# A change to a kernel

A Trainium2 kernel in Tile. Each change is traced through the code before it is run; then its result is given, and at the end why.

## The kernel

This version passes the check below.

~~~python
import math
from contextlib import ExitStack
import concourse.bass as bass
import concourse.tile as tile
from concourse import mybir
from concourse.masks import make_identity
from concourse._compat import with_exitstack
FP = mybir.dt.float32
AF = mybir.ActivationFunctionType
ALU = mybir.AluOpType
AX = mybir.AxisListType
P = 128
LN_EPS = 1e-5
MASKED = -1e9
UNIT = -MASKED
@with_exitstack
def kernel_body(
    ctx: ExitStack,
    tc: tile.TileContext,
    x: bass.AP,
    enc: bass.AP,
    mask: bass.AP,
    wq_w: bass.AP,
    wq_b: bass.AP,
    wk_w: bass.AP,
    wk_b: bass.AP,
    wv_w: bass.AP,
    wv_b: bass.AP,
    wo_w: bass.AP,
    wo_b: bass.AP,
    wf_re: bass.AP,
    wf_im: bass.AP,
    ffn_b: bass.AP,
    dft_cos: bass.AP,
    dft_sin: bass.AP,
    out: bass.AP,
):
    nc = tc.nc
    B, S, D = x.shape
    K = enc.shape[1]
    DH = 32
    H = D // DH
    NC = D // P
    NR = P // DH
    HH = H // 2
    TG = 4
    GQ = TG * P
    assert K == P and S % GQ == 0 and NC == 4 and NR == 4
    SCALE = 1.0 / math.sqrt(DH)
    const = ctx.enter_context(tc.tile_pool(name="const", bufs=1))
    big = ctx.enter_context(tc.tile_pool(name="big", bufs=1))
    work = ctx.enter_context(tc.tile_pool(name="work", bufs=2))
    small = ctx.enter_context(tc.tile_pool(name="small", bufs=4))
    ps_sc = ctx.enter_context(
        tc.tile_pool(name="ps_sc", bufs=2, space=bass.MemoryType.PSUM)
    )
    ps_tp = ctx.enter_context(
        tc.tile_pool(name="ps_tp", bufs=2, space=bass.MemoryType.PSUM)
    )
    ps_mm = ctx.enter_context(
        tc.tile_pool(name="ps_mm", bufs=2, space=bass.MemoryType.PSUM)
    )
    HD = D // 2
    HC = NC // 2
    def big_tile(tag, bufs, name):
        return big.tile([P, NC, D], FP, tag=tag, bufs=bufs, name=name)
    def chunks(rows):
        return rows.rearrange("(c p) n -> p c n", p=P)
    def const_tile(shape, name):
        return const.tile(shape, FP, tag=name, name=name)
    ident = const_tile([P, P], "ident")
    make_identity(nc, ident)
    ctx.enter_context(tc.manual_schedule())
    flip = const_tile([P, P], "flip")
    nc.vector.tensor_copy(flip, ident[:, P - 1 :: -1])
    power = const_tile([P, TG], "power")
    nc.vector.memset(power, -0.5)
    ngroups = B * S // GQ
    last = ngroups - 1
    def place(i):
        return divmod(i * GQ, S)
    rows, groups, masks = {}, {}, {}
    def load_rows(i):
        b, q0 = place(i)
        rows[i] = []
        for t in range(TG):
            xt = work.tile([P, D], FP, tag="rows", bufs=TG, name=f"rows_{i}_{t}")
            nc.sync.dma_start(xt, x[b, q0 + t * P : q0 + (t + 1) * P, :])
            rows[i].append(xt)
    def load_residual(i):
        b, q0 = place(i)
        xs = groups[i] = big_tile("x", 2, f"x_{i}")
        for t in range(TG):
            nc.sync.dma_start(xs[:, t, :], x[b, q0 + t * P : q0 + (t + 1) * P, :])
    def load_mask(i):
        b, q0 = place(i)
        mt = masks[i] = work.tile([P, TG, K], FP, tag="mask", name=f"mask_{i}")
        nc.sync.dma_start(
            mt, mask[b, 0, q0 : q0 + GQ, :].rearrange("(t p) k -> p t k", p=P)
        )
    bk = const_tile([P, NC], "bk")
    bq = const_tile([P, NC], "bq")
    wk = big_tile("qT", 2, "wk")
    wv = big_tile("qT", 2, "wv")
    wq = const_tile([P, NC, D], "wq")
    nc.scalar.dma_start(wk[:, :HC, :], chunks(wk_w[:HD, :]))
    enc_sb = []
    for b in range(B):
        e = work.tile([P, D], FP, tag="norm", bufs=3, name=f"enc_{b}")
        nc.sync.dma_start(e, enc[b])
        enc_sb.append(e)
    nc.sync.dma_start(wk[:, HC:, :], chunks(wk_w[HD:, :]))
    nc.scalar.dma_start(bk, wk_b.rearrange("(c p) -> p c", p=P))
    nc.scalar.dma_start(bq, wq_b.rearrange("(c p) -> p c", p=P))
    nc.scalar.dma_start(wq, chunks(wq_w))
    load_rows(0)
    load_mask(0)
    load_rows(1)
    nc.sync.dma_start(wv, chunks(wv_w))
    bv = const_tile([P, D], "bv")
    nc.sync.dma_start(bv, wv_b.partition_broadcast(P))
    wr = big_tile("x", 2, "wr")
    wi = big_tile("x", 2, "wi")
    row0 = const_tile([1, 2, D], "row0")
    nc.sync.dma_start(row0[:, 0, :], wf_re[0:1, :])
    nc.sync.dma_start(row0[:, 1, :], wf_im[0:1, :])
    nc.sync.dma_start(wr[:, :HC, :], chunks(wf_re[1 : HD + 1, :]))
    nc.sync.dma_start(wr[:, HC:, :], chunks(wf_re[HD:, :]))
    nc.sync.dma_start(wi[:, :HC, :], chunks(wf_im[1 : HD + 1, :]))
    nc.sync.dma_start(wi[:, HC:, :], chunks(wf_im[HD:, :]))
    dft = big_tile("pt", 6, "dft")
    nc.sync.dma_start(dft[:, :HC, :], chunks(dft_cos[HD:, :]))
    nc.sync.dma_start(dft[:, HC:, :], chunks(dft_sin[HD:, :]))
    wo = const_tile([P, NC, D], "wo")
    nc.sync.dma_start(wo, chunks(wo_w))
    bo = const_tile([P, D], "bo")
    nc.sync.dma_start(bo, wo_b.partition_broadcast(P))
    bf = const_tile([P, D], "bf")
    nc.sync.dma_start(bf, ffn_b.partition_broadcast(P))
    def transpose_rows(dst, src, name, eng):
        ps = ps_tp.tile([P, NC, P], FP, tag="tp", name=f"tp_{name}")
        for c in range(NC):
            nc.tensor.transpose(ps[:, c, :], src[:, c * P : (c + 1) * P], ident)
        if eng is nc.scalar:
            nc.scalar.copy(dst, ps)
        else:
            eng.tensor_copy(dst, ps)
    def chain(name, lhs, rhs, width=D):
        ps = ps_mm.tile([P, D], FP, tag="mm", name=name)
        for c in range(NC):
            nc.tensor.matmul(
                ps[:, :width], lhs(c), rhs(c), start=(c == 0), stop=(c == NC - 1)
            )
        return ps[:, :width]
    def statistics(xt, mv, name):
        st = small.tile([P, 6], FP, tag="st", name=f"st_{name}")
        nc.vector.bn_stats(st, xt)
        nc.vector.bn_aggr(mv, st)
    def inverse_deviations(rstd, var):
        nc.gpsimd.tensor_scalar(rstd, var, LN_EPS, None, ALU.add)
        nc.gpsimd.tensor_tensor(rstd, rstd, power[:, : rstd.shape[1]], ALU.pow)
    def normalize(dst, src, mv, rstd):
        nc.vector.tensor_scalar(
            dst, src, mv[:, 0:1], rstd, ALU.subtract, ALU.mult
        )
    rels, stats, xnTs, qTs = {}, {}, {}, {}
    def relative(i, t, eng):
        xt = rows[i][t]
        d = work.tile([P, D], FP, tag="rel", bufs=4, name=f"rel_{i}_{t}")
        eng.tensor_scalar(d, xt, xt[:, 0:1], None, ALU.subtract)
        rels.setdefault(i, []).append(d)
    def query_statistics(i, first, end):
        if first == 0:
            mv = small.tile([P, TG, 2], FP, tag="mv", name=f"mv_{i}")
            rstd = small.tile([P, TG], FP, tag="rstd", name=f"rstd_{i}")
            stats[i] = mv, rstd
        mv, rstd = stats[i]
        for t in range(first, end):
            statistics(rels[i][t], mv[:, t, :], f"a{i}_{t}")
        if i == 0:
            inverse_deviations(rstd[:, first:end], mv[:, first:end, 1])
        elif end == TG:
            inverse_deviations(rstd, mv[:, :, 1])
    def query_norm(i, t):
        mv, rstd = stats[i]
        normalize(rels[i][t], rels[i][t], mv[:, t, :], rstd[:, t : t + 1])
    def query_transposes(i, t):
        if t == 0:
            xnTs[i] = big_tile("xnT", 1, f"xnT_{i}")
        transpose_rows(
            xnTs[i][:, :, t * P : (t + 1) * P], rels[i][t], f"a{i}_{t}", nc.scalar
        )
    class Queries:
        def __init__(self, i, g):
            self.i, self.g = i, g
        def pe(self):
            i, g = self.i, self.g
            if g == 0:
                qTs[i] = big_tile("qT", 2, f"qT_{i}")
            self.ps = chain(
                f"q_{i}_{g}",
                lambda c: wq[:, c, g * P : (g + 1) * P],
                lambda c: xnTs[i][:, c, :],
            )
        def evict(self):
            nc.scalar.activation(
                qTs[self.i][:, self.g, :],
                self.ps,
                AF.Identity,
                bias=bq[:, self.g : self.g + 1],
            )
        on_vector = False
    weights = {}
    def scores(i, t):
        b = place(i)[0]
        sc = [
            ps_sc.tile([P, 2, NC, K], FP, tag="sc", name=f"sc_{i}_{t}_{hf}")
            for hf in range(2)
        ]
        for g in range(NC):
            for r in range(NR):
                rows = slice(r * DH, (r + 1) * DH)
                nc.tensor.matmul(
                    sc[r // 2][:, r % 2, g, :],
                    qTs[i][rows, g, t * P : (t + 1) * P],
                    kT[rows, g, b * K : (b + 1) * K],
                    start=True,
                    stop=True,
                )
        return sc
    class Softmax:
        def __init__(self, i, t, hf, sc):
            self.n = f"{i}_{t}_{hf}"
            self.sc = sc
            self.mrow = masks[i][:, t, :].unsqueeze(1).to_broadcast([P, HH, K])
        def masked(self):
            self.w = work.tile([P, HH, K], FP, tag="w", bufs=5, name=f"w_{self.n}")
            nc.vector.tensor_tensor(
                self.w, self.sc.rearrange("p r g k -> p (r g) k"), self.mrow, ALU.mult
            )
        def maxima(self):
            w = self.w
            nc.vector.scalar_tensor_tensor(w, w, 0.0, w, ALU.is_equal, ALU.subtract)
            self.nmax = small.tile([P, HH], FP, tag="nmax", name=f"nmax_{self.n}")
            nc.vector.tensor_reduce(self.nmax, w, AX.X, ALU.min)
            nc.vector.tensor_scalar(self.nmax, self.nmax, UNIT, None, ALU.mult)
        def exponentials(self):
            w = self.w
            self.den = small.tile([P, HH], FP, tag="den", name=f"den_{self.n}")
            for h in range(HH):
                nc.scalar.activation(
                    w[:, h, :],
                    w[:, h, :],
                    AF.Exp,
                    bias=self.nmax[:, h : h + 1],
                    scale=-UNIT,
                    accum_out=self.den[:, h : h + 1],
                )
        def divided(self):
            w = self.w
            rden = small.tile([P, HH], FP, tag="rden", name=f"rden_{self.n}")
            nc.vector.reciprocal(rden, self.den)
            nc.gpsimd.tensor_tensor(
                w, w, rden.unsqueeze(2).to_broadcast([P, HH, K]), ALU.mult
            )
    pts = {}
    def transposed_weights(i, t, first, end):
        if t == 0 and first == 0:
            pts[i] = [big_tile("pt", 6, f"pt_{i}_{g}") for g in range(NC)]
        ws = weights[i, t]
        for g in range(first, end):
            ps = ps_tp.tile([P, NR, P], FP, tag="tp", name=f"tpw_{i}_{t}_{g}")
            for r in range(NR):
                nc.tensor.transpose(
                    ps[:, r, :], ws[r // 2].w[:, (r % 2) * NC + g, :], ident
                )
            nc.scalar.copy(pts[i][g][:, :, t * P : (t + 1) * P], ps)
    cTs = {}
    def context(i, first, end):
        b = place(i)[0]
        if first == 0:
            cTs[i] = big_tile("cT", 1, f"cT_{i}")
        cT = cTs[i]
        for g in range(first, end):
            ps = ps_mm.tile([P, GQ], FP, tag="mm", name=f"c_{i}_{g}")
            for r in range(NR):
                h = g * NR + r
                nc.tensor.matmul(
                    ps[r * DH : (r + 1) * DH, :],
                    v[:, b, h * DH : (h + 1) * DH],
                    pts[i][g][:, r, :],
                    start=True,
                    stop=True,
                )
            nc.scalar.copy(cT[:, g, :], ps)
    def output_bias(i):
        xs = groups[i]
        for t in range(TG):
            nc.gpsimd.tensor_tensor(xs[:, t, :], xs[:, t, :], bo, ALU.add)
    fstats = {}
    class Project:
        def __init__(self, i, t):
            self.i, self.t = i, t
        def pe(self):
            i, t = self.i, self.t
            self.ps = chain(
                f"o_{i}_{t}",
                lambda c: cTs[i][:, c, t * P : (t + 1) * P],
                lambda c: wo[:, c, :],
            )
        def evict(self):
            xt = groups[self.i][:, self.t, :]
            nc.vector.tensor_tensor(xt, self.ps, xt, ALU.add)
        on_vector = True
    def ffn_statistics(i, t):
        n = f"f{i}_{t}"
        mv = small.tile([P, 2], FP, tag="mvf", name=f"mv_{n}")
        rstd = small.tile([P, 1], FP, tag="rstdf", name=f"rstd_{n}")
        statistics(groups[i][:, t, :], mv, n)
        inverse_deviations(rstd, mv[:, 1:2])
        fstats[i, t] = mv, rstd
    norms, nTs = {}, {}
    def ffn_norm(i, t):
        xt = groups[i][:, t, :]
        mv, rstd = fstats.pop((i, t))
        n = work.tile([P, D], FP, tag="norm", bufs=3, name=f"norm_f{i}_{t}")
        normalize(n, xt, mv, rstd)
        nc.gpsimd.tensor_tensor(xt, xt, bf, ALU.add)
        norms[i, t] = n
    def ffn_transposes(i, t):
        nTs[i, t] = work.tile([P, NC, P], FP, tag="nT", name=f"nT_{i}_{t}")
        transpose_rows(nTs[i, t], norms.pop((i, t)), f"f{i}_{t}", nc.scalar)
    class Ffn:
        def __init__(self, i, t):
            self.i, self.t = i, t
        def pe(self):
            nT = nTs.pop((self.i, self.t))
            self.ps = chain(
                f"y_{self.i}_{self.t}",
                lambda c: nT[:, c, :],
                lambda c: m_ffn[:, c, :],
            )
        def evict(self):
            b, q0 = place(self.i)
            xt = groups[self.i][:, self.t, :]
            nc.vector.tensor_tensor(xt, self.ps, xt, ALU.add)
            nc.sync.dma_start(
                out[b, q0 + self.t * P : q0 + (self.t + 1) * P, :], xt
            )
        on_vector = True
    encT = work.tile([P, NC, B * K], FP, tag="w", bufs=5, name="encT")
    kT = const_tile([P, NC, B * K], "kT")
    v = const_tile([P, B, D], "v")
    def keys():
        nc.scalar.mul(bk, bk, SCALE / UNIT)
        for b in range(B):
            transpose_rows(
                encT[:, :, b * K : (b + 1) * K], enc_sb[b], f"enc_{b}", nc.vector
            )
        for g in range(NC):
            ps = chain(
                f"k_{g}",
                lambda c: wk[:, c, g * P : (g + 1) * P],
                lambda c: encT[:, c, :],
                B * K,
            )
            nc.scalar.activation(
                kT[:, g, :], ps, AF.Identity, bias=bk[:, g : g + 1], scale=SCALE / UNIT
            )
    class Values:
        def __init__(self, b):
            self.b = b
        def pe(self):
            self.ps = chain(
                f"v_{self.b}",
                lambda c: encT[:, c, self.b * K : (self.b + 1) * K],
                lambda c: wv[:, c, :],
            )
        def evict(self):
            nc.vector.tensor_tensor(v[:, self.b, :], self.ps, bv, ALU.add)
        on_vector = True
    m_ffn = const_tile([P, NC, D], "m_ffn")
    half = big_tile("pt", 6, "half")
    cols = big.tile([P, 4, HC, HD], FP, tag="cT", bufs=1, name="cols")
    class FoldRows:
        def __init__(self, name, t, other, sign, c):
            self.name, self.t, self.other, self.sign = name, t, other, sign
            self.c = c
        def pe(self):
            t, c = self.t, self.c
            self.low = ps_mm.tile([P, D], FP, tag="mm", name=f"low_{self.name}_{c}")
            nc.tensor.matmul(
                self.low, flip, t[:, HC - 1 - c, :], start=True, stop=True
            )
        def evict(self):
            t, c = self.t, self.c
            total, high = t[:, HC - 1 - c, :], t[:, HC + c, :]
            nc.vector.tensor_tensor(total, self.low, high, ALU.add)
            if c == 0:
                nc.vector.tensor_copy(total[0:1, :], high[0:1, :])
            nc.vector.tensor_tensor(high, high, self.low, ALU.subtract)
            if c == 0:
                nc.vector.tensor_scalar(
                    high[0:1, :], row0[:, self.other, :], self.sign, None, ALU.mult
                )
        on_vector = True
    def fold_columns():
        up, down = slice(HD + 1, D), slice(HD - 1, 0, -1)
        rp, rm, ip, im = wr[:, :HC, :], wr[:, HC:, :], wi[:, :HC, :], wi[:, HC:, :]
        for k, (x1, x2, op, first) in enumerate(
            (
                (rp[:, :, up], rp[:, :, down], ALU.add, rp[:, :, HD : HD + 1]),
                (im[:, :, up], im[:, :, down], ALU.add, im[:, :, HD : HD + 1]),
                (ip[:, :, down], ip[:, :, up], ALU.subtract, rp[:, :, 0:1]),
                (rm[:, :, up], rm[:, :, down], ALU.subtract, im[:, :, 0:1]),
            )
        ):
            nc.vector.tensor_tensor(cols[:, k, :, 1:], x1, x2, op)
            nc.vector.tensor_copy(cols[:, k, :, 0:1], first)
    class Half:
        def __init__(self, what, g):
            self.what, self.g = what, g
        def pe(self):
            what, g = self.what, self.g
            self.ps = chain(
                f"half_{what}_{g}",
                lambda i: cols[
                    :,
                    2 * what + i // HC,
                    HC - 1 - i if i < HC else i - HC,
                    g * P : (g + 1) * P,
                ],
                lambda i: dft[:, i, :],
            )
        def evict(self):
            nc.scalar.copy(half[:, self.what * HC + self.g, :], self.ps)
        on_vector = False
    class FfnMatrix:
        def __init__(self, g):
            self.g = g
        def pe(self):
            g = self.g
            self.ps = chain(
                f"m_{g}",
                lambda i: half[:, i, g * P : (g + 1) * P],
                lambda i: dft[:, i, :],
            )
        def evict(self):
            nc.scalar.mul(m_ffn[:, self.g, :], self.ps, 1.0 / D)
        on_vector = False
    carried = []
    def run(job):
        job.pe()
        job.evict()
    def call(work):
        for f, *args in work:
            f(*args)
    def slot(i, t, chains, turned=None, early=(), pool=(), on_a=(), on_b=(), on_c=(), end=()):
        first, second, third = chains
        sc = scores(i, t)
        halves = weights[i, t] = [Softmax(i, t, hf, sc[hf]) for hf in range(2)]
        halves[0].masked()
        while carried:
            carried.pop(0).evict()
        call(pool)
        call(early)
        halves[0].maxima()
        def start(job):
            if job:
                job.pe()
                if not job.on_vector:
                    job.evict()
        def finish(job):
            if job and job.on_vector:
                job.evict()
        start(first)
        if turned:
            transposed_weights(*turned, 0, NC // 2)
        halves[0].exponentials()
        halves[1].masked()
        finish(first)
        call(on_a)
        halves[1].maxima()
        start(second)
        if turned:
            transposed_weights(*turned, NC // 2, NC)
        halves[1].exponentials()
        halves[0].divided()
        finish(second)
        call(on_b)
        if third:
            third.pe()
            if end:
                third.evict()
            else:
                carried.append(third)
        call(end)
        halves[1].divided()
        call(on_c)
    keys()
    for t in range(TG):
        relative(0, t, nc.vector)
        query_statistics(0, t, t + 1)
        if t > 0:
            query_norm(0, t - 1)
    query_norm(0, TG - 1)
    for t in range(TG):
        query_transposes(0, t)
        relative(1, t, nc.gpsimd)
    query_statistics(1, 0, TG)
    for t in range(TG):
        query_norm(1, t)
    folds = [
        FoldRows(name, w, other, sign, c)
        for name, w, other, sign in (("wr", wr, 1, -1.0), ("wi", wi, 0, 1.0))
        for c in range(HC)
    ]
    for g in range(NC):
        run(Queries(0, g))
        if g > 0:
            run(folds[g - 1])
    halves_of = [Half(what, g) for what in range(2) for g in range(HC)]
    m = [FfnMatrix(g) for g in range(NC)]
    none = [None] * TG
    for i in range(ngroups):
        p, pp, n, nn = i - 1, i - 2, i + 1, i + 2
        has_n, has_nn = n <= last, nn <= last
        q = [Queries(n, g) for g in range(NC)] if has_n else none
        q_nn = Queries(nn, 0) if has_nn else None
        o = [Project(p, t) for t in range(TG)] if p >= 0 else none
        f_pp = [Ffn(pp, t) for t in range(TG)] if pp >= 0 else none
        f_p = Ffn(p, 0) if p >= 0 else None
        if i == 0:
            first, second = [Values(0), Values(1), q[0]], [q[1], q[2], q[3]]
            third, fourth = halves_of[:3], [halves_of[3], m[0], q_nn]
        else:
            if i == 1:
                first, second = [m[1], m[2], q[1]], [q[2], q[3], m[3]]
            else:
                first, second = [f_pp[1], f_pp[2], q[1]], [q[2], q[3], f_pp[3]]
            third, fourth = o[:3], [o[3], f_p, q_nn]
            if not has_n:
                first, second = [f_pp[1], f_pp[2], None], [f_pp[3], o[0], None]
                third, fourth = [o[1], o[2], None], [o[3], f_p, None]
        def ahead(*work):
            return list(work) if has_nn else []
        def behind(*work):
            return list(work) if p >= 0 else []
        def before(*work):
            return list(work) if pp >= 0 else []
        call(ahead((load_rows, nn)))
        if has_n:
            load_mask(n)
        call(before((load_residual, p)))
        slot(
            i,
            0,
            first,
            turned=(p, TG - 1) if p >= 0 else None,
            early=(
                [(query_transposes, n, t) for t in range(TG)]
                if i == 0
                else before((ffn_transposes, pp, 1), (ffn_transposes, pp, 2))
            ),
            pool=ahead(*[(relative, nn, t, nc.gpsimd) for t in range(TG)]),
            on_b=before((ffn_norm, pp, 3)) + ahead((query_statistics, nn, 0, 2)),
            on_c=ahead((query_statistics, nn, 2, TG)),
            end=(
                [(run, folds[3])] if i == 0 else [(context, p, 0, 2 if has_n else NC)]
            ),
        )
        slot(
            i,
            1,
            second,
            turned=(i, 0),
            early=(behind((context, p, 2, NC)) if has_n else [])
            + before((ffn_transposes, pp, 3)),
            pool=behind((output_bias, p)) if p > 0 else [],
            on_b=([(fold_columns,)] if i == 0 else [])
            + ahead((query_norm, nn, 0), (query_norm, nn, 1)),
        )
        if i == 0:
            load_residual(0)
            nc.vector.memset(dft[0:1, HC, :], 1.0)
        slot(
            i,
            2,
            third,
            turned=(i, 1),
            early=ahead((query_transposes, nn, 0), (query_transposes, nn, 1)),
            pool=behind((output_bias, p)) if p == 0 else [],
            on_b=behind((ffn_statistics, p, 0))
            + ahead((query_norm, nn, 2), (query_norm, nn, 3))
            + behind((ffn_norm, p, 0)),
            on_c=behind((ffn_statistics, p, 1)),
        )
        if i == last:
            load_residual(last)
        slot(
            i,
            3,
            fourth,
            turned=(i, 2),
            early=ahead((query_transposes, nn, 2), (query_transposes, nn, 3))
            + behind((ffn_transposes, p, 0)),
            on_a=behind((ffn_statistics, p, 2)),
            on_b=behind((ffn_statistics, p, 3), (ffn_norm, p, 1)),
            on_c=behind((ffn_norm, p, 2)),
        )
    while carried:
        carried.pop(0).evict()
    p = last - 1
    f = [Ffn(p, t) for t in range(TG)]
    ffn_transposes(p, 1)
    ffn_transposes(p, 2)
    run(f[1])
    ffn_norm(p, 3)
    run(f[2])
    ffn_transposes(p, 3)
    output_bias(last)
    run(f[3])
    transposed_weights(last, TG - 1, 0, NC)
    context(last, 0, NC)
    o = [Project(last, t) for t in range(TG)]
    f = [Ffn(last, t) for t in range(TG)]
    for t in range(TG):
        run(o[t])
        ffn_statistics(last, t)
        ffn_norm(last, t)
        if t >= 2:
            ffn_transposes(last, t - 2)
    for t in range(TG):
        run(f[t])
        if t + 2 < TG:
            ffn_transposes(last, t + 2)
_INS = [
    "x",
    "ctx_1024",
    "mask_Bx1xSxS2_fk0",
    "L0_xattn_wq_w",
    "L0_xattn_wq_b",
    "L0_xattn_wk_w",
    "L0_xattn_wk_b",
    "L0_xattn_wv_w",
    "L0_xattn_wv_b",
    "L0_xattn_wo_w",
    "L0_xattn_wo_b",
    "L0_ffn_w_freq_real",
    "L0_ffn_w_freq_imag",
    "L0_ffn_bias",
]
def kernel(**inputs):
    import numpy as np
    import concourse.bacc as bacc
    from concourse.bass_utils import run_bass_kernel_spmd
    arrays = {f"in_{n}_dram": np.ascontiguousarray(inputs[n]) for n in _INS}
    d = arrays["in_x_dram"].shape[-1]
    turn = np.arange(d)
    angle = 2.0 * np.pi * (np.outer(turn, turn) % d) / d
    arrays["dft_cos_dram"] = np.cos(angle).astype(np.float32)
    arrays["dft_sin_dram"] = np.sin(angle).astype(np.float32)
    nc = bacc.Bacc("TRN2", target_bir_lowering=False, num_devices=1)
    args = [
        nc.dram_tensor(n, a.shape, mybir.dt.from_np(a.dtype), kind="ExternalInput").ap()
        for n, a in arrays.items()
    ]
    shape = arrays["in_x_dram"].shape
    args.append(nc.dram_tensor("out_0_dram", shape, FP, kind="ExternalOutput").ap())
    with tile.TileContext(nc) as tc:
        kernel_body(tc, *args)
    r = run_bass_kernel_spmd(nc, [arrays], core_ids=[0])
    return r.results[0]["out_0_dram"]
~~~

## The check

Each version is built for the chip and then run in the instruction-level simulator with its race detector on. The run must end, and the outputs must be finite and agree with the reference within bounds. A version can fail by a data race, a semaphore race, a deadlock, NaN or inf, wrong values, a read of memory that it has not written, or a refusal by the build. The simulator fills memory that was never written with NaN and refuses most reads of bytes that still belong to an earlier tile. Tile gives a tile its slot at its first write; tiles of one tag take their slots in the order in which the code first writes them, while other ready work may be reordered; a deadlock over slots is found when the kernel is built.

## Change 1, to the kernel above

~~~diff
--- before.py
+++ after.py
@@ -343,7 +343,9 @@
         def evict(self):
             b, q0 = place(self.i)
             xt = groups[self.i][:, self.t, :]
-            nc.vector.tensor_tensor(xt, self.ps, xt, ALU.add)
+            nc.vector.scalar_tensor_tensor(
+                xt, self.ps, 1.0 / D, xt, ALU.mult, ALU.add
+            )
             nc.sync.dma_start(
                 out[b, q0 + self.t * P : q0 + (self.t + 1) * P, :], xt
             )
@@ -415,39 +417,49 @@
                 (rm[:, :, up], rm[:, :, down], ALU.subtract, im[:, :, 0:1]),
             )
         ):
-            nc.vector.tensor_tensor(cols[:, k, :, 1:], x1, x2, op)
-            nc.vector.tensor_copy(cols[:, k, :, 0:1], first)
-    class Half:
-        def __init__(self, what, g):
-            self.what, self.g = what, g
+            nc.gpsimd.tensor_tensor(cols[:, k, :, 1:], x1, x2, op)
+            nc.gpsimd.tensor_copy(cols[:, k, :, 0:1], first)
+    class Mirrored:
+        def __init__(self, name, lhs, dst):
+            self.name, self.lhs, self.dst = name, lhs, dst
         def pe(self):
-            what, g = self.what, self.g
-            self.ps = chain(
-                f"half_{what}_{g}",
-                lambda i: cols[
-                    :,
-                    2 * what + i // HC,
-                    HC - 1 - i if i < HC else i - HC,
-                    g * P : (g + 1) * P,
-                ],
-                lambda i: dft[:, i, :],
+            ps = ps_mm.tile([P, D], FP, tag="mm", name=self.name)
+            even, self.odd = ps[:, : HD + 1], ps[:, HD + 1 :]
+            for i in range(NC):
+                nc.tensor.matmul(
+                    even if i < HC else self.odd,
+                    self.lhs(i),
+                    dft[:, i, : HD + 1] if i < HC else dft[:, i, 1:HD],
+                    start=(i % HC == 0),
+                    stop=(i % HC == HC - 1),
+                )
+            one = ps_tp.tile([P, 1], FP, tag="tp", name=f"one_{self.name}")
+            nc.tensor.matmul(one, self.lhs(HC), ident[:, 0:1], start=True, stop=True)
+            add = small.tile([P, 1], FP, tag="add", name=f"add_{self.name}")
+            nc.scalar.copy(add, one)
+            nc.scalar.activation(
+                self.dst[:, : HD + 1], even, AF.Identity, bias=add
             )
         def evict(self):
-            nc.scalar.copy(half[:, self.what * HC + self.g, :], self.ps)
-        on_vector = False
-    class FfnMatrix:
-        def __init__(self, g):
-            self.g = g
-        def pe(self):
-            g = self.g
-            self.ps = chain(
-                f"m_{g}",
-                lambda i: half[:, i, g * P : (g + 1) * P],
-                lambda i: dft[:, i, :],
-            )
-        def evict(self):
-            nc.scalar.mul(m_ffn[:, self.g, :], self.ps, 1.0 / D)
-        on_vector = False
+            low, high = self.dst[:, 1:HD], self.dst[:, D - 1 : HD : -1]
+            nc.vector.tensor_tensor(high, low, self.odd, ALU.subtract)
+            nc.vector.tensor_tensor(low, low, self.odd, ALU.add)
+        on_vector = True
+    def half_of(what, g):
+        return Mirrored(
+            f"half_{what}_{g}",
+            lambda i: cols[
+                :,
+                2 * what + i // HC,
+                HC - 1 - i if i < HC else i - HC,
+                g * P : (g + 1) * P,
+            ],
+            half[:, what * HC + g, :],
+        )
+    def m_of(g):
+        return Mirrored(
+            f"m_{g}", lambda i: half[:, i, g * P : (g + 1) * P], m_ffn[:, g, :]
+        )
     carried = []
     def run(job):
         job.pe()
@@ -517,10 +529,9 @@
     ]
     for g in range(NC):
         run(Queries(0, g))
-        if g > 0:
-            run(folds[g - 1])
-    halves_of = [Half(what, g) for what in range(2) for g in range(HC)]
-    m = [FfnMatrix(g) for g in range(NC)]
+        run(folds[g])
+    h = [half_of(what, g) for what in range(2) for g in range(HC)]
+    m = [m_of(g) for g in range(NC)]
     none = [None] * TG
     for i in range(ngroups):
         p, pp, n, nn = i - 1, i - 2, i + 1, i + 2
@@ -531,11 +542,11 @@
         f_pp = [Ffn(pp, t) for t in range(TG)] if pp >= 0 else none
         f_p = Ffn(p, 0) if p >= 0 else None
         if i == 0:
-            first, second = [Values(0), Values(1), q[0]], [q[1], q[2], q[3]]
-            third, fourth = halves_of[:3], [halves_of[3], m[0], q_nn]
+            first, second = [Values(0), Values(1), q[0]], [q[1], q[2], h[0]]
+            third, fourth = [h[3], q[3], None], [m[0], m[1], q_nn]
         else:
             if i == 1:
-                first, second = [m[1], m[2], q[1]], [q[2], q[3], m[3]]
+                first, second = [m[2], m[3], q[1]], [q[2], q[3], None]
             else:
                 first, second = [f_pp[1], f_pp[2], q[1]], [q[2], q[3], f_pp[3]]
             third, fourth = o[:3], [o[3], f_p, q_nn]
@@ -564,10 +575,9 @@
             ),
             pool=ahead(*[(relative, nn, t, nc.gpsimd) for t in range(TG)]),
             on_b=before((ffn_norm, pp, 3)) + ahead((query_statistics, nn, 0, 2)),
-            on_c=ahead((query_statistics, nn, 2, TG)),
-            end=(
-                [(run, folds[3])] if i == 0 else [(context, p, 0, 2 if has_n else NC)]
-            ),
+            on_c=ahead((query_statistics, nn, 2, TG))
+            + ([(fold_columns,)] if i == 0 else []),
+            end=behind((context, p, 0, 2 if has_n else NC)),
         )
         slot(
             i,
@@ -577,18 +587,18 @@
             early=(behind((context, p, 2, NC)) if has_n else [])
             + before((ffn_transposes, pp, 3)),
             pool=behind((output_bias, p)) if p > 0 else [],
-            on_b=([(fold_columns,)] if i == 0 else [])
-            + ahead((query_norm, nn, 0), (query_norm, nn, 1)),
+            on_b=ahead((query_norm, nn, 0), (query_norm, nn, 1)),
+            end=[(run, h[1])] if i == 0 else [],
         )
         if i == 0:
             load_residual(0)
-            nc.vector.memset(dft[0:1, HC, :], 1.0)
         slot(
             i,
             2,
             third,
             turned=(i, 1),
-            early=ahead((query_transposes, nn, 0), (query_transposes, nn, 1)),
+            early=ahead((query_transposes, nn, 0), (query_transposes, nn, 1))
+            + ([(run, h[2])] if i == 0 else []),
             pool=behind((output_bias, p)) if p == 0 else [],
             on_b=behind((ffn_statistics, p, 0))
             + ahead((query_norm, nn, 2), (query_norm, nn, 3))
~~~

### Trace

1. The hunks, in order.
- `Ffn.evict`: the add becomes `scalar_tensor_tensor` with `1.0 / D`; one PSUM input, one SBUF input.
- `fold_columns`: moves from Vector to GpSimd; touches `wr`, `wi`, `cols`.
- `Half` and `FfnMatrix` become `Mirrored`: `mm` PSUM tile split 257 + 255, a `[P, 1]` tile of tag `tp`, a `[P, 1]` tile of new tag `add`, writes to `half` or `m_ffn`.
- Startup loop: all four folds run there.
- Group 0 jobs are rearranged: `second` ends in `h[0]`, `third = [h[3], q[3], None]`, `fourth = [m[0], m[1], q_nn]`. Group 1: `first = [m[2], m[3], q[1]]`, no `m[3]` in slot 1.
- Slot 0: `fold_columns` in `on_c`, `end` empty for i = 0. Slot 1: `end=[(run, h[1])]`. The memset of `dft[0:1, HC, :]` goes. Slot 2: `run, h[2]` after two `query_transposes`.

2. `Ffn.evict`. Does the scale match? `m_ffn` was multiplied by 1/D and now is not; the output is `ps * (1/D) + xt`, with `xt` already holding residual plus `bf`. Every `Ffn` goes through this evict. The bias stays outside the scale. Vector takes at most one tensor input from PSUM, and only `self.ps` is in PSUM. Equal values.

3. GpSimd folding. GpSimd may not touch PSUM; `wr`, `wi` and `cols` are all SBUF tiles. The widths are 255 for `up` (257..511), `down` (255..1) and `cols[..., 1:]` (1..255). The eight instructions write disjoint columns of `cols` and read none of them back, so the Q7 cores depend on nothing of one another. The operands come from Vector folds, which Tile orders. Legal.

4. `Mirrored` arithmetic. For k in 0..256, `even` is the cosine sum over chunks 0 and 1; `dft[:, i, 1:HD]` gives the sine sum for k = 1..255, stored at 257..511 of the bank. The old ones row added `lhs(HC)` row 0 everywhere. Now `ident[:, 0:1]` picks exactly that row into `one`, and it arrives as the bias of the 257-wide activation. The sine row 256 is now sin(πk), about 1e-16, so row 0 adds nothing through `odd`; the missing memset is compensated. `high` runs 511 down to 257, 255 elements, and takes low − odd; it is read before `low` is overwritten. k = 0 and 256 have zero sine. The values agree for both stages.

5. Does the second start damage `even` in the shared bank? The two groups run one after the other: i = 0, 1 then i = 2, 3. The Trainium skill's PSUM page states that `first_mm` clears bits over the bank, not data. `even` is complete before `odd` starts, so its sums survive. `one` sits in another bank, because live PSUM tiles are padded to banks.

6. Order of producers. `folds[3]` runs at startup. `fold_columns` comes at the end of slot 0, `h[0]` and `h[1]` in slot 1, `h[2]` and `h[3]` in slot 2, `m[0]`, `m[1]` in slot 3, `m[2]`, `m[3]` in slot 0 of group 1. The first `Ffn(0, 0)` is in slot 3 of group 1. `cols` (tag `cT`) is last read by `h[3]`, before `cT_0` is first written in group 1. `load_residual(0)` still follows the last reader of `wr`. Each name is written before its reader.

7. The empty `end` in slot 0 of group 0 puts `q[0]` into `carried`. Its eviction comes in slot 1 right after `halves[0].masked()`, before `q[1].pe()`. `mm` then holds one carried tile only, so the two buffers suffice. `qT_1` takes the slot of `wv`, whose last reader is `Values(1)`, earlier. No cycle here.

8. The move of `q[3]`. In group 0, n = 1, so `q[3]` is `Queries(1, 3)` and reads `xnTs[1][:, c, :]`. Before, it was `second[2]`, issued in slot 1; now it is `third[1]`, `start(second)` of slot 2. Who else uses the tag `xnT`? `xnTs[i] = big_tile("xnT", 1, ...)`: one buffer. Slot 2 calls `early=ahead((query_transposes, nn, 0), ...)` with nn = 2, and its t = 0 call creates `xnT_2`.

9. Is `has_nn` true at i = 0? `Values(0)` and `Values(1)` with `v` of `[P, B, D]` imply at least two batches. With only two groups, the passing code would take the `not has_n` branch at i = 1 and never run `m[1]` to `m[3]`. The passing kernel therefore has at least three groups, and nn = 2 ≤ last.

10. Walk slot 2 of group 0. PE issues the scores, then four transposes into `tp_a2_0`. ACT has `nc.scalar.copy(dst, ps)` into `xnT_2`, the first write to that tile. It needs the only `xnT` slot, which `xnT_1` holds until its last reader finishes. That reader is `q[3].pe()`, later in the code. PE fills `tp_a2_1` as well, and its copy stands behind the first.

11. Could PE simply go on to `q[3]`, since the blocked instruction is on ACT? After the transposes comes `run, h[2]`. Its matmuls take an `mm` buffer, then `one_half_1_0` needs a third `tp` buffer. `ps_tp` has bufs=2, both held by `tp_a2_0` and `tp_a2_1` pending the blocked ACT copies. PE stops there, and `q[3]` is behind it under `manual_schedule`.

12. Could a reordering scheduler escape? `mm` tiles are first written in code order: `half_1_0`, `half_1_1`, then `q_1_3`, with two buffers. `q_1_3` needs `half_1_0` or `half_1_1` released. Either needs its activation with `bias=add`, which needs its `one`, and the first of these, `one_half_1_0`, needs `tp_a2_0` or `tp_a2_1` released, which needs a copy into `xnT_2`, which needs `xnT_1` released, which needs `q_1_3`. The cycle closes through slots alone, whatever the order of the rest.

13. Remaining places. In group 1, `q[3]` is back in slot 1 ahead of the slot 2 transposes, so only group 0 has the inversion. `add` tiles are `[P, 1]` with four buffers, a trivial growth.

14. Weighing. The arithmetic, bank sharing and operand rules of the new transform hold. The displaced `q[3]` is certain on every schedule: the single `xnT` buffer is demanded for group 2 before the last read for group 1. The forecast is a deadlock over slots, expected at the build.

Verdict before the run: it deadlocks (chance of passing: 3 in 100).

### Result

The version deadlocked.

~~~text
DeadlockException: Deadlock detected!
Tile mask_2_831 (needed by I-832, InstDMACopy from kernel.py::98) is waiting for a slot of tag 'mask' of pool 'work' (bufs=2); all of that tag's slots are held by mask_0_109, mask_1_323.
Tile xnT_2_600 (needed by I-606, InstTensorCopy from kernel.py::145) is waiting for a slot of tag 'xnT' of pool 'big' (bufs=1); all of that tag's slots are held by xnT_1_353.
Tile one_half_1_0_618 (needed by I-619, InstMatmult from kernel.py::437) is waiting for a slot of tag 'tp' of pool 'ps_tp' (bufs=2); all of that tag's slots are held by tp_a2_0_601, tp_a2_1_607.
If the tiles on a line above must be live at the same time, raise bufs= for their tag or give some of them another tag.
  line 680, in kernel: with tile.TileContext(nc) as tc:
~~~

## Trying a fix

Steps 8 and 10 to 12 found this fault: xnT_2_600 waits for the one slot that xnT_1_353 holds until the displaced q[3], and one_half_1_0_618 waits behind tp_a2_0_601 and tp_a2_1_607. A repair must issue q[3] before slot 2's transposes; exchanging it with h[0] suffices.

~~~diff
--- before.py
+++ after.py
@@ -543,6 +543,6 @@
         f_p = Ffn(p, 0) if p >= 0 else None
         if i == 0:
-            first, second = [Values(0), Values(1), q[0]], [q[1], q[2], h[0]]
-            third, fourth = [h[3], q[3], None], [m[0], m[1], q_nn]
+            first, second = [Values(0), Values(1), q[0]], [q[1], q[2], q[3]]
+            third, fourth = [h[3], h[0], None], [m[0], m[1], q_nn]
         else:
             if i == 1:
~~~

With q[3] in slot 1, the last read of xnT_1 precedes the first write of xnT_2, so both tp copies can finish and h[2] gets its buffer. All four halves still precede m[0], and cols is released before cT_0. The moved h[0] takes one mm, tp and add buffer in turn, and its vector part follows in slot 2. A fault in the mirrored transform that the deadlock hid remains the main risk, a small one. Chance of passing: 88 in 100.

The patched version passed the check.

The run confirms the exchange: the build found an order and the check accepted the mirrored transform with it; the version was not run on a chip. The patch cures the fault. The "must" of the try is too strong: a second buffer for `xnT` would also remove the wait for `xnT_1`, if SBUF has room for it; that was not run. The patch gives up only the change's place for `q[3]` in slot 2 and for `h[0]` in slot 1. Another place to mend would be slot 2's `early` list, with `q[3]` run before the transposes of group 2.

## Why change 1 failed

The deciding rule is that tiles of one tag share its `bufs` slots and are first written in code order, so in a tag with one buffer the next tile's first write waits for the last reader of the tile before it. If that reader in turn waits for something behind that write, the build deadlocks. Here `q[3]` waits, through the `mm` and `tp` buffers of `h[2]`, for the copies into `xnT_2`. The rule comes from the stated rules and from `big_tile("xnT", 1, ...)`. Before the change, `second` was `[q[1], q[2], q[3]]`, which put that reader in slot 1.

On a chip. The build stops while the instructions are being ordered, so no program exists and nothing reaches a chip.

The trace in hindsight. The forecast was right. Steps 8 and 10 to 12 decided it: step 11 predicted the wait of `one_half_1_0` together with its holders, and step 12 closes the cycle through slots alone. Step 9 inferred three or more groups from code outside the change, since S is not printed; `xnT_2` and `mask_2` in the message settle it. The `mask_2` line is likely a consequence, since that load belongs to group 1 and `mask_0` is still needed in group 0. The arithmetic of step 4 and the bank sharing of step 5 were not tested by this failure, but the patched version keeps `Mirrored`, and the check accepted it.

To carry over. When a job is moved to a later slot in a hand-ordered pipeline, list the tiles it reads and, for each tag with N buffers, look for an earlier line that now makes the first write of the Nth next tile of that tag. Where there is one, check whether the job waits, by data, engine order or another tag's slots, for that write or for what stands behind it; if it does, and none of that tag's other slots comes free first, the build deadlocks.
